# A change to a kernel

A Trainium2 kernel in raw Bass. Each change is traced through the code before it is run; then its result is given, and at the end why.

## The inputs

From the reference program:

~~~python
kernel_name = 'mk_conv_attn_hybrid_d4_conv_nchw1024_r4_a5df83'
~~~

The reference program's inputs, by name, type and shape:

~~~text
x: float32 [4, 256, 16, 16]
L0_conv_w1: float32 [64, 256, 1, 1]
L0_conv_gn1_scale: float32 [64]
L0_conv_gn1_bias: float32 [64]
L0_conv_w_off: float32 [27, 64, 3, 3]
L0_conv_b_off: float32 [27]
L0_conv_w2: float32 [64, 64, 3, 3]
L0_conv_gn2_scale: float32 [64]
L0_conv_gn2_bias: float32 [64]
L0_conv_w3: float32 [256, 64, 1, 1]
L0_conv_gn3_scale: float32 [256]
L0_conv_gn3_bias: float32 [256]
L1_conv_in_proj_w: float32 [768, 256]
L1_conv_in_proj_b: float32 [768]
L1_conv_dw_w: float32 [256, 1, 3]
L1_conv_dw_b: float32 [256]
L1_conv_dbc_w: float32 [34, 256]
L1_conv_dbc_b: float32 [34]
L1_conv_A_log: float32 [2, 8]
L1_conv_Dparam: float32 [2]
L1_conv_mobius: float32 [2, 4]
L1_conv_out_proj_w: float32 [256, 256]
L1_conv_out_proj_b: float32 [256]
L2_attn_w_qkv: float32 [256, 768]
L2_attn_w_proj: float32 [256, 256]
L2_attn_b_proj: float32 [256]
L2_ffn_gate_w: float32 [8, 256]
L2_ffn_w1: float32 [8, 512, 256]
L2_ffn_w2: float32 [8, 256, 512]
L2_ffn_w3: float32 [8, 512, 256]
L3_attn_Wq: float32 [256, 256]
L3_attn_Wk: float32 [256, 256]
L3_attn_Wv: float32 [256, 256]
L3_attn_Wo: float32 [256, 256]
L3_attn_bo: float32 [256]
L3_ffn_Wg: float32 [256, 8]
L3_ffn_W1: float32 [8, 256, 1024]
L3_ffn_W2: float32 [8, 256, 1024]
L3_ffn_W3: float32 [8, 1024, 256]
~~~

## The kernel

This version passes the check below. Parts that the changes do not touch are left out, as marked.

~~~python
from contextlib import ExitStack
import numpy as np
import concourse.bass as bass
from concourse import mybir
F32 = mybir.dt.float32
BF16 = mybir.dt.bfloat16
I32 = mybir.dt.int32
U32 = mybir.dt.uint32
ACT = mybir.ActivationFunctionType
ALU = mybir.AluOpType
AX_X = mybir.AxisListType.X
P = 128
B, C, HW = 4, 256, 16
# ... lines 14 to 20 left out
S = 8
# ... lines 22 to 24 left out
HALF = P // 2
MAXBLK = ((2 * TOK + E * (HALF - 1)) // HALF + 1) // 2
BANK = 512
class GroupNorm:
    def __init__(self, name, sb, sem, parts, cols, eps):
# ... lines 30 to 32 left out
        self.square = sb(f"{name}_square", [parts, cols])
# ... lines 34 to 46 left out
    def partition_moments(self, dve):
# ... lines 48 to 52 left out
        dve.tensor_tensor(self.square[:], self.moments[:, :, 0], self.moments[:, :, 0],
                          ALU.mult).then_inc(self.s_moments, 1)
        dve.wait_ge(self.s_moments, 2)
        dve.tensor_tensor(self.moments[:, :, 1], self.moments[:, :, 1], self.square[:],
# ... lines 57 to 61 left out
    def variance(self, dve, psum):
# ... lines 63 to 65 left out
        dve.tensor_tensor(self.square[:], self.group[:, :, 0], self.group[:, :, 0],
                          ALU.mult).then_inc(self.s_var, 1)
        dve.wait_ge(self.s_var, 2)
        dve.scalar_tensor_tensor(self.var[:], self.group[:, :, 1], self.eps, self.square[:],
# ... lines 70 to 107 left out
        self.before = take(NT, N)
# ... lines 109 to 184 left out
def deformable_conv(nc, sem, sbuf, psum, k):
    with ExitStack() as ctx:
# ... lines 187 to 250 left out
        def _(sp):
# ... lines 252 to 254 left out
            for dst, src in ((pair, k.dram["pair"]), (gn64, k.dram["gn64"]), (w_off, k.dram["w_off"]), (b_off, k.dram["b_off"]),
                             (grid, k.dram["grid"]), (iota, k.dram["iota"]), (w2, k.dram["w2"]), (k.ident_sb, k.dram["ident"]),
# ... lines 257 to 272 left out
        def _(dve):
# ... lines 274 to 349 left out
            xs = x[:].rearrange("p t b n -> p (t b) n")
            for i in range(CT * B):
                dve.scalar_tensor_tensor(pre[:, i, :], psum[:, i // 2, (i % 2) * N:(i % 2) * N + N],
                                         g3.scale[:, i:i + 1], xs[:, i, :], ALU.mult, ALU.add).then_inc(s_pre, 1)
# ... lines 354 to 418 left out
        def _(pe):
# ... lines 420 to 460 left out
            for b in range(B):
                for j in range(BANKS):
# ... lines 463 to 470 left out
                    for a in range(GROUP):
                        s, tap = (GROUP * j + a) // TAPS, (GROUP * j + a) % TAPS
                        for t in range(NT):
                            last = pe.transpose(psum[:, J % 4, a * N + P * t:a * N + P * t + P],
                                                weights[:, b % 2, t, tap, P * s:P * s + P], k.ident_sb[:])
# ... lines 476 to 489 left out
def selective_scan(nc, sem, sbuf, psum, k):
# ... lines 491 to 493 left out
    with ExitStack() as ctx:
# ... lines 495 to 506 left out
        xs = sb("xs", [P, CT, B, N + 2])
# ... lines 508 to 572 left out
        PAIRS = HEADS * B // 2
# ... lines 574 to 587 left out
        def _(pool):
            pool.memset(xs[:, :, :, 0:1], 0.0).then_inc(s_zero, 1)
            pool.memset(xs[:, :, :, N + 1:N + 2], 0.0).then_inc(s_zero, 1)
# ... lines 591 to 606 left out
        def _(dve):
# ... lines 608 to 611 left out
            for t in range(CT):
                dve.wait_ge(s_silu, t + 1)
                dve.wait_ge(s_zero, 2)
                dve.tensor_scalar(conv[:, t], xs[:, t, :, 0:N], dw[:, t, 0:1], dw[:, t, 3:4], ALU.mult, ALU.add).then_inc(s_cv, 1)
                dve.wait_ge(s_cv, 3 * t + 1)
                dve.scalar_tensor_tensor(conv[:, t], xs[:, t, :, 1:N + 1], dw[:, t, 1:2], conv[:, t],
                                         ALU.mult, ALU.add).then_inc(s_cv, 1)
                dve.wait_ge(s_cv, 3 * t + 2)
                dve.scalar_tensor_tensor(conv[:, t], xs[:, t, :, 2:N + 2], dw[:, t, 2:3], conv[:, t],
# ... lines 621 to 721 left out
        def _(act):
            act.wait_ge(s_w_in, 16 * 3)
            act.activation(warm[:], b_in[:], ACT.Silu)
            def silu_in(i):
                act.wait_ge(s_in, i + 1)
                source = psum[:, BANKS_IN[i]:BANKS_IN[i] + 2, :].rearrange("p a n -> p (a n)")
                if i < CT:
                    target = xs[:, i, :, 1:N + 1]
# ... lines 730 to 783 left out
        def _(pe):
            for h in range(HEADS):
                for r in range(NT):
                    for t in range(NT):
                        last = pe.transpose(psum[:, 4 + h, N * r + P * t:N * r + P * t + P],
                                            order[:, h, t, P * r:P * r + P], k.ident_sb[:])
# ... lines 790 to 811 left out
            for i in range(TT // 2):
                for a in range(2):
                    for t in range(CT):
                        last = pe.transpose(psum[:, i, C * a + P * t:C * a + P * t + P],
                                            xf[:, t, P * (2 * i + a):P * (2 * i + a) + P], k.ident_sb[:])
# ... lines 817 to 842 left out
            def sum_states(i):
# ... lines 844 to 847 left out
                pe.matmul(psum[:, 6 + pair % 2, :], k.ident_sb[:], prod[:, i % DEEP, :],
                          start=(s == 0), stop=(s == S - 1)).then_inc(s_acc, 1)
            def spread(i, row, bank, done):
                h, half = i // S // 2, i // S % 2
                pe.matmul(psum[:, bank + i % 2, :], select[:, row * S + i % S, :],
# ... lines 853 to 872 left out
            for i in range(TT // 2):
                for a in range(2):
                    for t in range(CT):
                        last = pe.transpose(psum[:, i, C * a + P * t:C * a + P * t + P],
                                            k.x1[:, t].rearrange("p b n -> p (b n)")[:, P * (2 * i + a):P * (2 * i + a) + P],
                                            k.ident_sb[:])
                last.then_inc(s_x1t, 1)
            pe.wait_ge(s_ys, PAIRS)
            for i in range(TT // 2):
                pe.wait_ge(s_x1o, i + 1)
                for a in range(2):
                    for h in range(HEADS):
                        last = pe.transpose(psum[:, i, C * a + P * h:C * a + P * h + P],
                                            y_scan[:, h, P * (2 * i + a):P * (2 * i + a) + P], k.ident_sb[:])
# ... lines 887 to 944 left out
def square_identity(pe, k, bank, times):
    for _ in range(times):
        pe.matmul(bank[:, 0:P], k.ident_sb[:], k.ident_sb[:], start=True, stop=True)
# ... lines 948 to 971 left out
def attention(nc, sem, sbuf, psum, k, w, causal, tag, prefetch):
    with ExitStack() as ctx:
# ... lines 974 to 1222 left out
        def _(pe):
            def turn_image(i):
                pe.wait_ge(ln.s_out, 2 * i + 2)
                for t in range(CT):
                    for a in range(2):
                        last = pe.transpose(psum[:, 4 + i, N * t + P * a:N * t + P * a + P],
                                            normed[:, 2 * i + a, P * t:P * t + P], k.ident_sb[:])
# ... lines 1230 to 1283 left out
            def turn_maxima(g, taken):
# ... lines 1285 to 1287 left out
                for t in range(NT):
                    last = pe.transpose(psum[0:GROUP, 0, P * t:P * t + P], maxima[:, g, t, :], k.ident_sb[:])
# ... lines 1290 to 1325 left out
            def turn_contexts(g):
                pe.wait_ge(s_raw, g + 1)
                for a in range(NT):
                    for j in range(NT):
                        last = pe.transpose(psum[:, 6 + g % 2, N * a + P * j:N * a + P * j + P],
                                            raw[:, g % 2, N * j + P * a:N * j + P * a + P], k.ident_sb[:])
                last.then_inc(s_ct, 1)
            def turn_back(g):
                pe.wait_ge(s_div, g + 1)
                for a in range(NT):
                    last = pe.transpose(psum[:, 6 + g % 2, P * a:P * a + P], ctx_t[:, g % 2, a, :], k.ident_sb[:])
# ... lines 1337 to 1377 left out
CHUNK = 512
CHUNK_COLS = 2 * CT * CHUNK + CHUNK // P * C
RING_CHUNKS = 6
PAIRED = (MAXBLK + 1) // 2 * 2
HALVES = TOK // HALF
# ... lines 1383 to 1388 left out
def experts_ffn(nc, sem, sbuf, psum, k, w, chunks, s_loaded, tag, finish=None):
    RING_EXPERTS = RING_CHUNKS // chunks
    with ExitStack() as ctx:
# ... lines 1392 to 1399 left out
        earlier = sb("earlier", [P, 2, P], BF16)
# ... lines 1401 to 1439 left out
        xs = sb("xs", [P, 2, C])
        x_t = sb("x_t", [P, 2, CT, P])
        silu = sb("silu", [P, 2, CHUNK])
        gated = sb("gated", [P, 2, CHUNK])
# ... lines 1444 to 1459 left out
        s_table = sm("table_ready")
# ... lines 1461 to 1470 left out
        s_g = sm("gated")
# ... lines 1472 to 1481 left out
        X_BANK, Y_BANK, G_BANK = 7, 6, 4
        block = ctx.enter_context(nc.Block())
        PAIRS = MAXBLK // 2 - 1
        assert MAXBLK % 2 == 0
        @block.sync
        def _(sp):
# ... lines 1488 to 1494 left out
            sp.wait_ge(s_table, 1)
# ... lines 1496 to 1512 left out
        def _(pool):
# ... lines 1514 to 1521 left out
            def load_x(j, odd, turned=None):
# ... lines 1523 to 1527 left out
                pool.indirect_dma_start(out=xs[:, odd, :], out_offset=None, in_=k.rows_in,
# ... lines 1529 to 1553 left out
        def _(dve):
# ... lines 1555 to 1593 left out
            step(dve.tensor_scalar(base[:], base[:], float(HALF), None, ALU.mult))
# ... lines 1595 to 1633 left out
            dve.tensor_copy(free_at[:], block_end[:]).then_inc(s_table, 1)
            def gate(q, b):
                dve.wait_ge(s_up, 2 * q + 2)
                dve.wait_ge(s_si, q + 1)
                dve.tensor_tensor(gated[:, b, :], silu[:, b, :], psum[:, 2 * b + 1, :], ALU.mult).then_inc(s_g, 1)
            def take_x(j, b):
                dve.wait_ge(s_xt, j + 1)
                dve.tensor_copy(x_t[:, b].rearrange("p t n -> p (t n)"), psum[:, X_BANK, 0:C]).then_inc(s_xto, 1)
            def copy_down(j, c, b):
                at = dve.value_load(table[0:1, 0, bass.ds(j, 1), 1:2], min_val=0, max_val=(RING_EXPERTS - 1) * chunks * CHUNK_COLS)
# ... lines 1644 to 1648 left out
                dve.wait_ge(s_table, 1)
                dve.tensor_copy(w_down[:, b, :], k.ring[:, bass.ds(at + start, CHUNK // P * C)]).then_inc(s_wd, 1)
# ... lines 1651 to 1655 left out
            dve.wait_ge(s_table, 1)
# ... lines 1657 to 1696 left out
        def _(act):
# ... lines 1698 to 1704 left out
            act.activation(silu[:, 0, 0:1], k.ident_sb[:, 0:1], ACT.Silu)
# ... lines 1706 to 1708 left out
            def take_gated(q, b):
                act.wait_ge(s_gt, q + 1)
                act.activation(gated_t[:, b, :], psum[:, G_BANK + b, :], ACT.Copy).then_inc(s_gto, 1)
            def second_expert(j):
                act.wait_ge(s_table, 1)
                loads = act.value_load(table[0:1, 1, bass.ds(j, 1), 1:2], min_val=16, max_val=16 * E)
                at = act.value_load(table[0:1, 0, bass.ds(j, 1), 1:2], min_val=0,
                                    max_val=(RING_EXPERTS - 1) * chunks * CHUNK_COLS)
                return loads, at
            def copy_up(second, c, side, b):
                loads, at = second
# ... lines 1720 to 1722 left out
                act.wait_ge(s_table, 1)
                act.activation(w_up[:, b, CT * CHUNK * side:CT * CHUNK * (side + 1)],
                               k.ring[:, bass.ds(at + start, CT * CHUNK)], ACT.Copy).then_inc(s_wu, 1)
            second = second_expert(0)
            for side in range(2):
                copy_up(second, 0, side, 0)
            if chunks == 1:
                second = second_expert(1)
            copy_up(second, chunks - 1, 0, 1)
            silu_of(0, 0)
            copy_up(second, chunks - 1, 1, 1)
            if chunks == 2:
                take_gated(0, 0)
                second = second_expert(1)
                copy_up(second, 0, 0, 0)
                silu_of(1, 1)
                copy_up(second, 0, 1, 0)
            def block_step(i, odd, more=True):
                j = 2 * i + (1 if odd else 2)
                if chunks == 2:
                    second = second_expert(j)
                    take_gated(2 * j - 1, 1)
                    copy_up(second, 1, 0, 1)
                    silu_of(2 * j, 0)
                    copy_up(second, 1, 1, 1)
                    take_gated(2 * j, 0)
                    if more:
                        second = second_expert(j + 1)
                        copy_up(second, 0, 0, 0)
                    silu_of(2 * j + 1, 1)
                    if more:
                        copy_up(second, 0, 1, 0)
                else:
                    take_gated(j - 1, 1 - odd)
                    if more:
                        second = second_expert(j + 1)
                        copy_up(second, 0, 0, 1 - odd)
                    silu_of(j, odd)
                    if more:
                        copy_up(second, 0, 1, 1 - odd)
            block_step(0, 1)
            block_step(0, 0)
            with act.Fori(1, PAIRS) as i:
                block_step(i, 1)
                block_step(i, 0)
            block_step(PAIRS, 1, more=False)
            take_gated(chunks * MAXBLK - 1, 1)
            if finish is not None:
                for i in range(TT // 2):
                    act.wait_ge(s_ft, i + 1)
                    act.activation(k.x1[:, :, i, :], psum[:, i, :].rearrange("p (t n) -> p t n", t=CT), ACT.Copy).then_inc(s_fo, 1)
        @block.tensor
        def _(pe):
            square_identity(pe, k, psum[:, 7, :], 9)
            for i in range(TT // 2):
                if i:
                    square_identity(pe, k, psum[:, 7, :], 3)
                pe.wait_ge(ln.s_out, 2 * i + 2)
                for t in range(CT):
                    for a in range(2):
                        last = pe.transpose(psum[:, i, N * t + P * a:N * t + P * a + P],
                                            normed[:, 2 * i + a, P * t:P * t + P], k.ident_sb[:])
                last.then_inc(s_ht, 1)
            pe.wait_ge(s_w, 16 * 9)
            pe.wait_ge(s_hto, TT // 2)
            for T in range(TT):
                for t in range(CT):
                    last = pe.matmul(psum[:, 4, E * T:E * T + E], h_t[:, t, P * T:P * T + P], gate_w[:, t, :],
                                     start=(t == 0), stop=(t == CT - 1))
            last.then_inc(s_lg, 1)
            pe.wait_ge(s_r, 8)
            ranks = psum[:, 5, 0:TT * E]
            pe.matmul(ranks, earlier[:, 0, :], either[:].rearrange("p t e -> p (t e)"), start=True, stop=False)
            for T in range(TT - 1):
                pe.matmul(ranks[:, E * (T + 1):].rearrange("p (t e) -> p t e", e=E), earlier[:, 1, :],
                          either[:, T:T + 1, :].broadcast_to([P, TT - 1 - T, E]), start=False, stop=(T == TT - 2))
            for T in range(TT):
                last = pe.matmul(psum[:, 6, 0:E], earlier[:, 1, :], either[:, T, :], start=(T == 0), stop=(T == TT - 1))
            last.then_inc(s_rank, 1)
            for c in range(2):
                pe.wait_ge(s_hot, c + 1)
                pe.wait_ge(s_lab, 2 * (c + 1))
                for T in range(TT):
                    last = pe.matmul(psum[:, 7, 0:2 * PAIRED], row_hot[:, c, T, :], label_hot[:, c, T].rearrange("p l b -> p (l b)"),
# ... lines 1807 to 1818 stand in the diff
                    pe.wait_ge(s_wu, 2 * q + side + 1)
                    for t in range(CT):
                        start = CHUNK * (CT * side + t)
                        pe.matmul(psum[0:HALF, 2 * b + side, :], x_t[:, xb, t, 0:HALF],
                                  k.ring[:, bass.ds(at + (CHUNK_COLS * c + start), CHUNK)], start=(t == 0), stop=(t == CT - 1))
                        last = pe.matmul(psum[HALF:P, 2 * b + side, :], x_t[:, xb, t, HALF:P],
                                         w_up[:, b, start:start + CHUNK], start=(t == 0), stop=(t == CT - 1))
                    last.then_inc(s_up, 1)
# ... lines 1827 to 1833 stand in the diff
                pe.wait_ge(s_wd, q + 1)
                for a in range(CHUNK // P):
                    start, stop = c == 0 and a == 0, c == chunks - 1 and a == CHUNK // P - 1
                    column = CHUNK_COLS * c + 2 * CT * CHUNK + C * a
                    pe.matmul(psum[0:HALF, Y_BANK, 0:C], gated_t[:, b, P * a:P * a + HALF],
                              k.ring[:, bass.ds(at + column, C)], start=start, stop=stop)
                    last = pe.matmul(psum[HALF:P, Y_BANK, 0:C], gated_t[:, b, P * a + HALF:P * a + P],
                                     w_down[:, b, C * a:C * a + C], start=start, stop=stop)
                last.then_inc(s_dn[c], 2)
            def ring_column(j):
                return pe.value_load(table[0:1, 0, bass.ds(j, 1), 0:1], min_val=0,
                                     max_val=(RING_EXPERTS - 1) * chunks * CHUNK_COLS)
            pe.wait_ge(s_slot, 1)
            square_identity(pe, k, psum[:, 6, :], 12)
            at = ring_column(0)
            turn_x(0, 0, 16)
            pe.wait_ge(s_xto, 1)
            up(0, 0, 0, at, 0)
            if chunks == 2:
                turn_gated(0, 0)
            turn_x(1, 1, 16)
            if chunks == 2:
                up(1, 0, 1, at, 1)
                down(0, 0, at, 0)
            def block_step(i, odd, at_before, more=True):
                j = 2 * i + (1 if odd else 2)
                at = ring_column(j)
                for c in range(chunks):
                    b = c if chunks == 2 else odd
                    q = chunks * j + c
                    turn_gated(q - 1, 1 - b)
                    if c == chunks - 1 and more:
                        turn_x(j + 1, 1 - odd, 16 * (i + 2))
                    if c == 0:
                        pe.wait_ge(s_xto, j + 1)
                    up(q, odd, b, at, c)
                    if c == chunks - 1:
                        before = j if chunks == 2 else j - 1
                        if above_zero(before):
                            pe.wait_ge(s_y, before)
                    if c == 0:
                        down(q - 1, 1 - b, at_before, chunks - 1)
                    else:
                        down(q - 1, 1 - b, at, c - 1)
                return at
            def turn(i):
                block_step(i, 0, block_step(i, 1, ring_column(2 * i)))
            turn(0)
            with pe.Fori(1, PAIRS) as i:
                turn(i)
            at = block_step(PAIRS, 1, ring_column(2 * PAIRS), more=False)
            turn_gated(chunks * MAXBLK - 1, 1)
            pe.wait_ge(s_y, MAXBLK - 1)
            down(chunks * MAXBLK - 1, 1, at, chunks - 1)
            if finish is not None:
                for i in range(TT // 2):
                    pe.wait_ge(s_t, 4 * (i + 1))
                    for t in range(CT):
                        for a in range(2):
                            last = pe.transpose(psum[:, i, N * t + P * a:N * t + P * a + P],
                                                k.t[:, 2 * i + a, P * t:P * t + P], k.ident_sb[:])
                    last.then_inc(s_ft, 1)
class Shared:
    pass
def _host_arrays(inputs):
    bf16 = mybir.dt.np(BF16)
    f = {n: np.asarray(a) for n, a in inputs.items()}
    a = {}
    def tiles(m, rows=P):
        return np.ascontiguousarray(m.reshape((m.shape[0] // rows, rows) + m.shape[1:]).swapaxes(0, 1))
    def per_image(v):
        return np.repeat(v[..., None], B, axis=-1)
    a["x"] = np.ascontiguousarray(f["x"].reshape(B, CT, P, N).transpose(2, 1, 0, 3))
    a["w1"] = np.tile(tiles(f["L0_conv_w1"].reshape(CB, C).T), (1, 1, 2))
    w_off = f["L0_conv_w_off"].reshape(27, CB, 3, 3).transpose(2, 1, 3, 0)
    a["w_off"] = np.stack([np.concatenate([w_off[0], w_off[1]]), np.concatenate([w_off[2], np.zeros_like(w_off[2])])], 1)
    a["b_off"] = np.tile(f["L0_conv_b_off"].reshape(1, 27), (P, 1))
    w2 = f["L0_conv_w2"].reshape(CB, CB, TAPS).transpose(1, 2, 0).reshape(CB, TAPS * CB)
    a["w2"] = np.concatenate([w2, np.zeros_like(w2)])
    w3 = f["L0_conv_w3"].reshape(C, CB).T
# ... lines 1914 to 1973 left out
    a["steps"] = np.tile(np.arange(0, TOK, HALF, dtype=np.float32), (P, 1))
# ... lines 1975 to 1979 left out
def build(nc, k, out):
    with ExitStack() as ctx:
# ... lines 1982 to 1985 left out
        psum = ctx.enter_context(nc.psum_tensor("psum", [P, 8, BANK], F32))
        k.ident_sb = sb("ident_sb", [P, P])
# ... lines 1988 to 2042 left out
~~~

## The check

Each version is built for the chip and then run in the instruction-level simulator with its race detector on. The run must end, and the outputs must be finite and agree with the reference within bounds. A version can fail by a data race, a semaphore race, a deadlock, NaN or inf, wrong values, a read of memory that it has not written, or a refusal by the build. The simulator fills memory that was never written with NaN and refuses most reads of bytes that still belong to an earlier tile.

## Change 1, to the kernel above

~~~diff
--- before.py
+++ after.py
@@ -1807,12 +1807,19 @@
                                      start=(c == 0 and T == 0), stop=(c == 1 and T == TT - 1))
             last.then_inc(s_turn, 1)
             pe.wait_ge(s_table, 1)
+            def turn_square(out, square):
+                pe.wait_ge(s_table, 1)
+                for at in (0, HALF):
+                    for row in (0, HALF):
+                        last = pe.matmul(out[at:at + HALF, row:row + HALF], square[row:row + HALF, at:at + HALF],
+                                         k.ident_sb[row:row + HALF, row:row + HALF], start=True, stop=True)
+                return last
             def turn_x(j, b, loads):
                 pe.wait_ge(s_x[b], loads)
                 if above_zero(j):
                     pe.wait_ge(s_xto, j)
                 for t in range(CT):
-                    last = pe.transpose(psum[:, X_BANK, P * t:P * t + P], xs[:, b, P * t:P * t + P], k.ident_sb[:])
+                    last = turn_square(psum[:, X_BANK, P * t:P * t + P], xs[:, b, P * t:P * t + P])
                 last.then_inc(s_xt, 1)
             def up(q, xb, b, at, c):
                 for side in range(2):
@@ -1827,7 +1834,7 @@
             def turn_gated(q, b):
                 pe.wait_ge(s_g, q + 1)
                 for a in range(CHUNK // P):
-                    last = pe.transpose(psum[:, G_BANK + b, P * a:P * a + P], gated[:, b, P * a:P * a + P], k.ident_sb[:])
+                    last = turn_square(psum[:, G_BANK + b, P * a:P * a + P], gated[:, b, P * a:P * a + P])
                 last.then_inc(s_gt, 1)
             def down(q, b, at, c):
                 pe.wait_ge(s_gto, q + 1)
~~~

### Trace

1. Hunk 1 adds `turn_square(out, square)`: a `pe.wait_ge(s_table, 1)`, then four 64x64 matmuls against diagonal blocks of `k.ident_sb`. `turn_x` calls it for t = 0, 1 on `psum[:, 7, ...]` from `xs[:, b, ...]`. Hunk 2 makes `turn_gated` call it for a = 0..3 on `psum[:, 4 + b, ...]` from `gated[:, b, ...]`. The increments of `s_xt` and `s_gt` stay on `last`.

2. Are the values a transpose? A matmul gives lhsT.T @ rhs. For (at, row), lhsT is `square[row:row+64, at:at+64]` (K=64, M=64) and rhs is a 64x64 identity. So out[at+m, row+n] = square[row+n, at+m]. The pairs (0,0), (0,64), (64,0), (64,64) tile all 128x128 outputs once, so indices and coverage are right.

3. Are the operands legal? lhsT and rhs both start at partition `row`, and the output at partition `at`; each is 0 or 64. N=64 stays inside one bank. `xs`, `gated` and `ident_sb` show no dtype argument, like the other buffers used as float32. Row and column tile positions (row, at) follow from the starts, and nothing there is refused.

4. Could `start=True` erase a sum in progress? Bank 7 receives the x blocks only, after the label matmuls, and banks 4 and 5 the gated blocks, after the logits and ranks. Each matmul is a complete group over its own 64 columns. Clearing bits leaves neighbouring data in place, so later calls into the same bank do not lose earlier blocks. The Y sum lives in bank 6 and the up sums in banks 0 to 3; none is touched.

5. Does the extra wait block? `dve.tensor_copy(free_at[:], block_end[:]).then_inc(s_table, 1)` supplies the value, and `pe.wait_ge(s_table, 1)` already stands just above the new function. On the first call, in `turn_x(0, 0, 16)`, the count is already there. Inside `pe.Fori` it is met again at once, provided nothing lowers it; no printed line does.

6. Does the local name `at` in the loop damage the ring column? It is local to `turn_square`; `up` and `down` receive theirs as parameters. That is closed by scope.

7. Is `last` enough for the readers? `take_x` waits `s_xt >= j + 1` and reads `psum[:, X_BANK, 0:C]`. The Trainium skill's TensorE page says matmuls start and end in program order, so the (64, 64) piece of t = 1 ends last and one increment covers the eight. The same holds for sixteen in `turn_gated`. Reuse of bank 7 is held by `pe.wait_ge(s_xto, j)`; reuse of the gated bank is unchanged by the edit.

8. Are the four matmuls safe against each other? Before, one transpose used all 128 rows. Now K=64 at row 0 occupies row groups 0-1, and K=64 at row 64 occupies row groups 2-3: two row tiles. For `turn_x(0, 0, 16)`, t = 0: (0,0) writes bank 7, partitions 0-63, columns 0-63; the next, (0,64), writes bank 7, partitions 0-63, columns 64-127. No semaphore stands between them.

9. Matmuls on distinct row groups run concurrently, starting about 4 ns apart, so in-order completion does not keep their writes apart. The Trainium skill's PSUM page states that different row tiles cannot access one PSUM bank at the same time, that software must synchronize them, and that two such writes of one tiling mode into one bank and quadrant raise the collision. Disjoint columns therefore do not close this.

10. Middle and last trips: (0,64) then (64,0) also changes row tile in bank 7, and (64,0) then (64,64) repeats the conflict on partitions 64-127. In `turn_gated(q - 1, 1 - b)` sixteen pieces alternate rows 0 and 64 in bank 4 or 5. The final `turn_gated(chunks * MAXBLK - 1, 1)` does so in bank 5.

11. Does the passing code share this? `up` writes `psum[0:HALF, ...]` and `psum[HALF:P, ...]` of one bank with K=128: different column tiles, the same full row span, and disjoint partitions. That form is allowed; the row split is new.

12. Arithmetic, bounds and semaphores close. What stays open is the unsynchronized pair of row tiles in one bank and quadrant, met first in `turn_x(0, 0, 16)`. The forecast is a PSUM bank conflict; the remaining doubt is whether the checker treats successive matmuls on this engine as ordered.

Verdict before the run: it fails with a data race (chance of passing: 33 in 100).

### Result

The version failed with a data race.

~~~text
PsumBankConflict: PSUM bank conflict (core 0): PE WRITE(psum) and the earlier PE WRITE(psum) both use PSUM bank 7, partitions 0-31, and nothing orders them: the earlier instruction is PE instruction #1208 and engine PE is only synchronized with PE instructions through #1195. PSUM collision: two Tensor Engine matmuls from different row tiles (stationary operands at SBUF partitions 0 and 64, tiling mode 64x64) write the same PSUM bank quadrant (partitions 0-63 and 0-63) without ordering. The PE array runs different row tiles of one tiling mode concurrently; on trn2 this is NRT error 1004 (PSUM_COLLISION) at 4 or more fp32 columns per matmul and silently wrong sums at 1-2 columns.
Prior Instruction I-4436 :  PE Matmult wait:S[f2_table_ready]>=1 out=[dt.float32@psum_set+3584:[[4096, 64], [1, 64]]] in=[dt.float32@ident_sb_set:[[128, 64], [1, 64]], dt.float32@f2_xs_set:[[512, 64], [1, 64]]] start_tensor_calc=True stop_tensor_calc=True tile_size=(64, 64) tile_position=(0, 0) 
Current Instruction I-4437 :  PE Matmult out=[dt.float32@psum_set+3648:[[4096, 64], [1, 64]]] in=[dt.float32@ident_sb_set+8256:[[128, 64], [1, 64]], dt.float32@f2_xs_set+32768:[[512, 64], [1, 64]]] start_tensor_calc=True stop_tensor_calc=True tile_size=(64, 64) tile_position=(64, 0) 
~~~

## Trying a fix

Steps 8 to 10 found it: I-4436 at tile_position (0, 0) and I-4437 at (64, 0) are the row = 0 and row = 64 products of `turn_x`, both writing bank 7, partitions 0-63. Full-K operands remove the row tiles in both callers while keeping four 64x64 outputs.

~~~diff
--- before.py
+++ after.py
@@ -1812,6 +1812,6 @@
                 for at in (0, HALF):
                     for row in (0, HALF):
-                        last = pe.matmul(out[at:at + HALF, row:row + HALF], square[row:row + HALF, at:at + HALF],
-                                         k.ident_sb[row:row + HALF, row:row + HALF], start=True, stop=True)
+                        last = pe.matmul(out[at:at + HALF, row:row + HALF], square[:, at:at + HALF],
+                                         k.ident_sb[:, row:row + HALF], start=True, stop=True)
                 return last
             def turn_x(j, b, loads):
~~~

Every product now spans all 128 input rows, so only column tiles 0 and 64 alternate, on disjoint partitions, as in `up`. The sum over k of square[k, at+m] * ident[k, row+n] is still square[row+n, at+m]. Semaphore counts and storage do not change. The new risk is a NaN or infinity in an unused half, which a zero weight would spread through the longer sum; the earlier full-height reads make unwritten input unlikely. Chance of passing: 91 in 100.

The patched version passed the check.

The pass confirms that full-height operands remove the conflict in `turn_x` and, through the shared function, in `turn_gated`; the patched version was not run on a chip. It cures the fault and adds no wait. It gives up the 64-row contraction and any overlap between row tiles, but keeps four 64x64 outputs per square. The pass also shows that the longer sums met no NaN that spoiled the outputs.

## Why change 1 failed

The rule that decides the case is in the Trainium skill's PSUM page: different row tiles may not access one PSUM bank at the same time, and software must synchronize them. Before the change, each `pe.transpose` read all 128 rows, so consecutive transposes into a bank shared one row tile.

A chip would be harmed: by the PSUM page, row-tile writes of at least 4 fp32 columns raise error 1004, and these have 64.

The trace in hindsight. Steps 8 and 9 decided it, and they hold. Recounted: two blocks of four pieces make eight in `turn_x`, and four blocks make sixteen in `turn_gated`.

The result settles step 12's doubt: the checker does not take successive matmuls of different row tiles of one tiling mode as ordered when they write one bank and quadrant. It also bears out step 3, since the build placed the tiles by the operands' starts and accepted them. The conflicts that step 10 names in banks 4 and 5 were not reached in the failing run, which stopped at bank 7; the patched version removes them too, through the same function.

The float32 reading in step 3 rested on an unprinted default. The message shows float32 for `xs` and `ident_sb`, and `gated` does not appear in it.

To carry over. When a full-height matmul or transpose is split along its contraction rows, check whether two pieces of one tiling mode that nothing synchronizes start at different SBUF partitions yet write one PSUM bank and quadrant; program order on the Tensor engine and disjoint columns do not keep different row tiles of one tiling mode apart.
